# A change to a kernel

A Trainium2 kernel in raw Bass. Each change is traced through the code before it is run; then its result is given, and at the end why.

## The inputs

From the reference program:

~~~python
kernel_name = 'mk_gnn_resnorm_d4_gnn_r16_982e66'
~~~

The reference program's inputs, by name, type and shape:

~~~text
x: float32 [3125, 128]
src: int32 [103125]
dst: int32 [103125]
edge_type_3: int32 [103125]
L0_gnn_W: float32 [3, 128, 128]
L0_gnn_a_src: float32 [3, 128]
L0_gnn_a_dst: float32 [3, 128]
L0_gnn_b: float32 [3, 128]
L1_gnn_g_in: float32 [128]
L1_gnn_be_in: float32 [128]
L1_gnn_w1: float32 [128, 256]
L1_gnn_b1: float32 [256]
L1_gnn_g1: float32 [256]
L1_gnn_be1: float32 [256]
L1_gnn_w2: float32 [256, 128]
L1_gnn_b2: float32 [128]
L1_gnn_g2: float32 [128]
L1_gnn_be2: float32 [128]
L2_gnn_W: float32 [3, 128, 128]
L2_gnn_att_src: float32 [3, 4, 32]
L2_gnn_att_dst: float32 [3, 4, 32]
L2_gnn_bias: float32 [3, 128]
L2_gnn_rel_w: float32 [3]
L3_gnn_wq: float32 [128, 128]
L3_gnn_bq: float32 [128]
L3_gnn_wk: float32 [128, 128]
L3_gnn_bk: float32 [128]
L3_gnn_wv: float32 [128, 128]
L3_gnn_bv: float32 [128]
L3_gnn_wo: float32 [128, 128]
L3_gnn_bo: float32 [128]
L3_gnn_w1: float32 [128, 512]
L3_gnn_b1: float32 [512]
L3_gnn_w2: float32 [512, 128]
L3_gnn_b2: float32 [128]
L3_gnn_g1: float32 [128]
L3_gnn_be1: float32 [128]
L3_gnn_g2: float32 [128]
L3_gnn_be2: float32 [128]
~~~

## The kernel

This version passes the check below. Parts that the changes do not touch are left out, as marked.

~~~python
from contextlib import ExitStack
import concourse.bass as bass
from concourse import mybir
F32 = mybir.dt.float32
F16 = mybir.dt.float16
BF16 = mybir.dt.bfloat16
I32 = mybir.dt.int32
U32 = mybir.dt.uint32
ALU = mybir.AluOpType
ACT = mybir.ActivationFunctionType
AX = mybir.AxisListType
N = 3125
P = 125
NB = N // P
D = 128
# ... lines 16 to 18 left out
CH = P
NCH = E // CH
R = 3
DG = 5
NG = N // DG
GW = R * NB * DG
GE = GW + 1
SUB = 25
NSUB = E // SUB
ROW = CH // SUB
WIN = 2
STAGES = 3
# ... lines 31 to 47 left out
def prepare(nc, K, S):
    HEAD = 112
    CUT = 63
    SPLIT = (slice(0, HEAD), slice(HEAD, P))
    with ExitStack() as ctx:
        sb = lambda name, shape, dt: ctx.enter_context(nc.sbuf_tensor(name, shape, dt))
        ei = K.hx[:].rearrange("p b f -> p (b f)").bitcast(I32)[:, 0:3 * NCH].rearrange("p (k c) -> p k c", k=3)
        ef = K.zT[0:P, 0:3 * NCH].rearrange("p (k c) -> p k c", k=3)
        q = sb("q", [P, NCH], F32)
        q5 = sb("q5", [P, NCH], F32)
        top = sb("subtop", [P, NCH // SUB], F32)
        shared_room = sb("above", [P, 10313], F32)
        above = shared_room[:].bitcast(F16)[:, 0:NCH // SUB * NG].rearrange("p (c g) -> p c g", c=NCH // SUB)
        ones = sb("ones16", [P, P], F16)
        picked = sb("picked", [P, P, DG], F32)
        gi = sb("gi", [P, DG], I32)
        gf = sb("gf", [P, DG], F32)
        gb = sb("gb", [P, DG], F32)
        wlo = sb("wlo", [P, DG], F32)
        need = sb("need", [P, DG], F32)
# ... lines 68 to 74 stand in the diff
        ki = sb("ki", [P, GE], I32)
        pi = sb("pi", [P, PAD, 2], I32)
        wt = sb("wt", [D, 6, D], F32)
# ... lines 78 to 90 stand in the diff
                for h in SPLIT:
                    sp.dma_start(ei[h, 1], K.dst_in.rearrange("(p c) -> p c", p=P)[h]).then_inc(dst_loaded, 16)
                for k, edges in ((0, K.src_in), (2, K.typ_in)):
                    for h in SPLIT:
                        sp.dma_start(ei[h, k], edges.rearrange("(p c) -> p c", p=P)[h]).then_inc(src_loaded, 16)
                sp.dma_start(K.cols[:], K.cols_in).then_inc(consts, 16)
                sp.dma_start(K.wext[:, :, 0:D], K.w_in.rearrange("k f j -> f k j")).then_inc(consts, 16)
                sp.dma_start(K.rows[:], K.rows_in.partition_broadcast(128)).then_inc(consts, 16)
                for h in SPLIT:
                    sp.dma_start(K.x[h], K.x_in.rearrange("(b p) f -> p b f", p=P)[h]).then_inc(consts, 16)
                sp.wait_ge(keys_ready, 2)
                for h in SPLIT:
                    sp.dma_start(K.edge_keys[:].rearrange("(p c) -> p c", p=P)[h],
                                 K.keys[h].rearrange("p c k -> p (c k)")).then_inc(keys_out, 16)
                sp.wait_ge(keys_out, 32)
                for dst, src in ((K.w1[:], K.w1_in.rearrange("f (j o) -> f j o", j=2)),
# ... lines 107 to 110 left out
                    sp.dma_start(dst, src).then_inc(weights, 16)
                sp.wait_ge(consts, 80)
                sp.wait_ge(weights, 128)
            @block.gpsimd
            def _(pool):
                pool.iota(si[:], [[1, P], [P, DG]], channel_multiplier=0).then_inc(iotas, 1)
                pool.memset(K.ident[:], 0.0).then_inc(cleared, 1)
                pool.memset(K.ident16[:], 0.0).then_inc(cleared, 1)
                pool.memset(K.zeros[:], 0.0).then_inc(made, 1)
                pool.wait_ge(cleared, 2)
                for mat in (K.ident, K.ident16):
                    pool.affine_select(out=mat[:], in_=mat[:], compare_op=ALU.not_equal, fill=1.0, base=0,
                                       pattern=[[-1, 128]], channel_multiplier=1).then_inc(made, 1)
                pool.iota(gi[:], [[P, DG]], channel_multiplier=1).then_inc(iotas, 1)
# ... lines 125 to 136 stand in the diff
            def _(v):
                link = Chain(v, own)
                fs, fd, ft = ef[:, 0], ef[:, 1], ef[:, 2]
                link(v.memset(ones[:], 1.0))
                v.wait_ge(iotas, 1)
                link(v.tensor_copy(order[:], si[:]))
                v.wait_ge(dst_loaded, 32)
                link(v.tensor_copy(fd, ei[:, 1]))
                link(v.tensor_scalar(q5[:], fd, -2.0, 1.0 / DG, ALU.add, ALU.mult))
                link(v.tensor_scalar(q5[:], q5[:], ROUND, None, ALU.add))
                link(v.tensor_scalar(q5[:], q5[:], -ROUND, None, ALU.add))
                v.wait_ge(src_loaded, 64)
                v.tensor_copy(ft, ei[:, 2]).then_inc(own, 1)
                link.n += 1
# ... lines 151 to 154 left out
                v.scalar_tensor_tensor(K.keys[:, :, 0], q[:], -float(P), fs, ALU.mult, ALU.add).then_inc(keys_ready, 1)
                link(v.scalar_tensor_tensor(fd, q5[:], float(GW - DG), fd, ALU.mult, ALU.add))
                link(v.scalar_tensor_tensor(fd, ft, float(NB * DG), fd, ALU.mult, ALU.add))
                v.scalar_tensor_tensor(K.keys[:, :, 1], q[:], float(DG), fd, ALU.mult, ALU.add).then_inc(keys_ready, 1)
                link(v.tensor_reduce(top[:], q5[:].rearrange("p (c e) -> p c e", e=SUB), AX.X, ALU.max))
# ... lines 160 to 163 left out
                link(v.tensor_scalar(gb[:], gf[:], float(GW), None, ALU.mult))
                v.tensor_copy(K.group_base[:], ti[:])
                v.tensor_copy(K.iota_col[:], ki[:])
                v.tensor_copy(K.iota_pair[:], pi[:])
                v.wait_ge(made, 3)
                v.wait_ge(counted, 2)
                for n, (c0, c1) in enumerate(((0, CUT), (CUT, P))):
                    v.tensor_tensor(picked[:, c0:c1], K.ps[0:P, 5 + n, 0:(c1 - c0) * DG].rearrange("p (c j) -> p c j", j=DG),
                                    K.ident[0:P, c0:c1].unsqueeze(2).to_broadcast([P, c1 - c0, DG]),
                                    ALU.mult).then_inc(own, 1)
                link.n += 2
                v.wait_ge(own, link.n)
                link(v.tensor_reduce(wlo[:], picked[:].rearrange("p c j -> p j c"), AX.X, ALU.add))
                link(v.tensor_scalar(need[:], wlo[:], float(NSUB - WIN * ROW), None, ALU.min))
                v.tensor_copy(rows[:], need[:]).then_inc(rows_ready, 1)
                v.wait_ge(consts, 80)
# ... lines 180 to 199 stand in the diff
                v.wait_ge(relw_exp, 1)
# ... lines 201 to 219 stand in the diff
            def _(act):
                def clear(tile):
                    tile = tile.rearrange("p (n w) -> p n w", w=320)
# ... lines 223 to 228 stand in the diff
                    act.wait_ge(xturned, min(4 * n + 4, NB))
# ... lines 230 to 242 stand in the diff
                    for n, (c0, c1) in enumerate(((0, CUT), (CUT, P))):
                        ins = pe.matmul(K.ps[0:P, 5 + n, 0:(c1 - c0) * DG], ones[:], above[:, c, c0 * DG:c1 * DG],
# ... lines 245 to 255 stand in the diff
                    pe.transpose(K.ps[:, x_bank(b // 4), b % 4 * P:b % 4 * P + P], K.x[:, b], K.ident[0:P, 0:P]
                                 ).then_inc(xturned, 1)
                pe.wait_ge(filled, 27)
                pe.wait_ge(wmoved, 2)
                for k in range(6):
                    pe.matmul(K.ps[:, 7, 8 * k:8 * k + 8], wt[:, k], a[:, k], start=True, stop=True).then_inc(scored, 1)
                pe.wait_ge(wext_ready, 1)
                pe.wait_ge(rows_ready, 1)
                pe.wait_ge(xmoved, 7)
                for n, (b0, b1) in enumerate(TRIPLES):
                    if n >= 3:
                        pe.wait_ge(projv, n - 2)
# ... lines 268 to 275 stand in the diff
                            pe.transpose(K.ps[0:P, j, n * P:(n + 1) * P], win[:, j, w, :, k],
                                         K.ident[0:P, 0:P]).then_inc(turned, 1)
@phase
def count_edges(nc, K, S):
    OHS = 5
    SLOTS = 25
    STEPS = NCH // SLOTS
    HALVES = ((0, 13), (13, NB))
    ADDED = (3, 8, 13, 18, 23)
    with ExitStack() as ctx:
        sb = lambda name, shape, dt: ctx.enter_context(nc.sbuf_tensor(name, shape, dt))
        lo1 = K.lo_room[:].rearrange("p (s l w) -> p s l w", l=PAD, w=WIN)
        col1 = K.col_room
        Q = Scores(None, lambda n: S("first_" + n), 1, D + 2, K.hx, 3, like=K.first)
        ad = K.lo_room[:].bitcast(F32)[:, 0:NB * P].rearrange("p (b c) -> p b c", c=P)
        stage, total = K.stage, K.total
        lo_wide = K.lo_room[:, 0:SLOTS * PAD].rearrange("p (s l) -> p s l", l=PAD)
        (hot, counted, taken, summed, diag, wide_hot, wide_used, moved, still) = (
            S("count_" + n) for n in ("hot", "counted", "taken", "summed", "diag",
                                      "wide_hot", "wide_used", "moved", "still"))
        stored = K.stored
        with nc.Block() as block:
            @block.gpsimd
            def _(pool):
                with pool.Fori(0, NB) as i:
                    pool.wait_ge(moved, 5 * i + 7)
                    for own in [stage[0:P, bass.ds(i % STAGES, 1), r, bass.ds(i, 1), 0:P] for r in range(R)] + \
                            [total[0:P, bass.ds(i % 2, 1), bass.ds(i, 1), 0:P]]:
                        own = own.rearrange("p a h d -> p (a h) d")
                        pool.tensor_tensor(own, own, K.ident16[0:P, 0:P].unsqueeze(1), ALU.add).then_inc(diag, 1)
# ... lines 306 to 308 left out
            def _(v):
                wide = v.value_load(K.wide[0:1, 0:1], min_val=0, max_val=1)
                with v.If(wide < 1):
                    with v.Fori(0, NB) as i:
                        for b in range(P // DG):
                            v.wait_ge(counted, i * (P // DG) + b + 1)
                            if b % OHS == 0:
                                v.tensor_tensor(
                                    lo1[:, b:b + OHS], K.iota_pair[:].unsqueeze(1).to_broadcast([P, OHS, PAD, WIN]),
                                    K.window_lo[:, bass.ds(i * (P // DG) + b, OHS)].unsqueeze(2)
                                    .to_broadcast([P, OHS, PAD, WIN]), ALU.is_equal)
                            for w in range(WIN):
                                ins = v.tensor_scalar(
                                    col1[:, b % OHS * WIN + w], K.iota_col[:],
                                    K.window_col[:, bass.ds(i * (P // DG) + b, 1), w], None, ALU.is_equal)
# ... lines 324 to 346 left out
            def _(pe):
                pe.sem_inc(counted, OHS)
                pe.sem_inc(moved, 1)
                def add_up(i, n, own=True):
                    slot, q = (i % STAGES, n - 1) if own else ((i + STAGES - 1) % STAGES, 4)
                    pe.wait_ge(taken, i * (P // DG) + 5 * n + OHS)
                    pe.wait_ge(moved, 5 * i + n + 1)
                    for half, (h0, h1) in enumerate(HALVES):
                        for r in range(R):
                            ins = pe.matmul(K.ps[0:P, OHS + half, 0:(h1 - h0) * NB], K.ident16[0:P, 0:P],
                                            stage[0:P, bass.ds(slot, 1), r, h0:h1, bass.ds(25 * q, 25)]
                                            .rearrange("p a h d -> p (a h) d"), start=(r == 0), stop=(r == R - 1))
                    ins.then_inc(summed, 1)
                wide = pe.value_load(K.wide[0:1, 0:1], min_val=0, max_val=1)
                with pe.If(wide < 1):
                    with pe.Fori(0, NB) as i:
                        for b in range(P // DG):
                            s = b % OHS
                            pe.wait_ge(hot, i * (P // DG) + b + 1)
                            pe.wait_ge(taken, i * (P // DG) + b + 1)
                            for w in range(WIN):
                                ins = pe.matmul(K.ps[0:P, s, 0:GW], lo1[:, b, 0:P, w], col1[:, s * WIN + w, 0:GW],
                                                start=(w == 0), stop=(w == WIN - 1))
                            ins.then_inc(counted, 1)
                            if b in ADDED:
                                add_up(i, ADDED.index(b), own=(b != ADDED[0]))
                with pe.Else():
                    pe.sem_inc(wide_used, 1)
                    def five_groups(i):
                        for s in range(OHS):
                            pe.wait_ge(taken, i * OHS + s + 1)
                            pe.matmul(K.ps[:, s, :], K.zeros[0:P, 0:128], K.zeros[0:P], start=True, stop=True)
                            with pe.Fori(0, STEPS) as c:
                                pe.wait_ge(wide_hot, i * (OHS * STEPS) + s * STEPS + c + 1)
                                for w in range(SLOTS):
                                    ins = pe.matmul(K.ps[0:P, s, 0:GW], lo_wide[:, w, 0:P], col1[:, w, 0:GW],
                                                    start=False, stop=False, skip_group_check=True)
                                ins.then_inc(wide_used, 1)
                            pe.matmul(K.ps[:, s, 0:128], K.zeros[0:P, 0:128], K.zeros[0:P, 0:128], start=False, stop=False,
                                      skip_group_check=True).then_inc(counted, 1)
# ... lines 387 to 392 left out
                pe.wait_ge(taken, NB * (P // DG) + OHS)
                pe.sem_inc(still, 1)
                add_up(NB, 0, own=False)
                for m in range(7):
# ... lines 397 to 399 left out
                    pe.matmul(K.ps[0:P, m, 0:w], K.wext[:, 0, D + 1:D + 2].to_broadcast([D, P]),
                              K.zT[:, 500 * m:500 * m + w], start=True, stop=True).then_inc(Q.adp, 1)
            @block.scalar
            def _(act):
                act.sem_inc(taken, OHS)
                def move_total(i, n):
# ... lines 406 to 409 left out
                    for half, (h0, h1) in enumerate(HALVES):
                        ins = act.activation(total[0:P, bass.ds(slot, 1), h0:h1, 25 * q:25 * q + 25]
                                             .rearrange("p a h d -> p (a h) d"),
                                             K.ps[0:P, OHS + half, 0:(h1 - h0) * NB].rearrange("p (h d) -> p h d", d=NB),
                                             ACT.Copy)
                    ins.then_inc(moved, 1)
                with act.Fori(0, NB) as i:
                    act.wait_ge(stored, 64 * i + 64)
                    for b in range(P // DG):
                        act.wait_ge(counted, i * (P // DG) + b + 1 + OHS)
                        dst = stage[0:P, bass.ds(i % STAGES, 1), :, :, DG * b:DG * (b + 1)]
                        act.activation(dst.rearrange("p a r h d -> p (a r h) d"),
                                       K.ps[0:P, b % OHS, 0:GW].rearrange("p (x d) -> p x d", d=DG),
                                       ACT.Copy).then_inc(taken, 1)
# ... lines 424 to 427 left out
                for m in range(7):
                    n = min(4, NB - 4 * m)
                    act.wait_ge(Q.adp, m + 1)
                    act.activation(ad[:, 4 * m:4 * m + n, 0:P], K.ps[0:P, m, 0:n * P].rearrange("p (b c) -> p b c", c=P),
                                   ACT.Copy).then_inc(Q.adt, 1)
# ... lines 433 to 436 left out
            def _(sp):
                sp.sem_inc(stored, 64 * STAGES)
                with sp.Fori(0, NB) as i:
                    sp.wait_ge(diag, 4 * i + 4)
                    sp.wait_ge(stored, 64 * i + 64 * STAGES)
                    for r in range(R):
                        sp.dma_start(K.counts[r, :, bass.ds(i, 1)].rearrange("p a h d -> p (a h d)"),
                                     stage[:, bass.ds(i % STAGES, 1), r].rearrange("p a h d -> p (a h d)")).then_inc(stored, 16)
                    sp.dma_start(K.counts_all[:, bass.ds(i, 1)].rearrange("p a h d -> p (a h d)"),
                                 total[:, bass.ds(i % 2, 1)].rearrange("p a h d -> p (a h d)")).then_inc(stored, 16)
@phase
def turn_to_columns(nc, K, S, tag, src, dst):
    turned = S(tag + "_turned")
    with nc.Block() as block:
        @block.tensor
        def _(pe):
            for k in range(NB):
                pe.transpose(K.ps[:, k // 4, (k % 4) * P:(k % 4 + 1) * P], src[0:P, k, 0:D],
                             K.ident[0:P, 0:P]).then_inc(turned, 1)
        def move(eng, bank):
            eng.wait_ge(turned, min(4 * bank + 4, NB))
            w = min(4 * P, N - 4 * P * bank)
            out, got = dst[:, 4 * P * bank:4 * P * bank + w], K.ps[:, bank, 0:w]
            return out, got
        @block.vector
        def _(v):
            for bank in range(0, 7, 2):
                out, got = move(v, bank)
                v.tensor_copy(out, got)
        @block.scalar
        def _(act):
            for bank in range(1, 7, 2):
                out, got = move(act, bank)
                act.activation(out, got, ACT.Copy)
@phase
def batch_norm(nc, K, S, tag, z, out, g=None, b=None, relu=False, rows=None, bias=None):
    with ExitStack() as ctx:
        sb = lambda name, shape, dt: ctx.enter_context(nc.sbuf_tensor(tag + name, shape, dt))
# ... lines 475 to 477 left out
        own, rstd, turned, filled_v, filled_a = (S(tag + "_" + n) for n in
                                                 ("own", "rstd", "turned", "filledv", "filleda"))
        with nc.Block() as block:
            def bank(eng, m):
                eng.wait_ge(turned, min(4 * m + 4, NB))
                w = min(500, N - 500 * m)
                return z[:, 500 * m:500 * m + w], K.ps[:, m, 0:w]
            if rows is not None:
                @block.tensor
                def _(pe):
                    for k in range(NB):
                        pe.transpose(K.ps[:, k // 4, (k % 4) * P:(k % 4 + 1) * P], rows[0:P, k, 0:D],
                                     K.ident[0:P, 0:P]).then_inc(turned, 1)
            @block.vector
            def _(v):
                link = Chain(v, own)
                for m in range(7):
                    if rows is not None and m % 2 == 0:
                        dst, got = bank(v, m)
                        v.tensor_scalar(dst, got, 1.0 if bias is None else bias, None,
                                        ALU.mult if bias is None else ALU.add).then_inc(filled_v, 1)
                        v.wait_ge(filled_v, m // 2 + 1)
                    elif rows is not None:
# ... lines 501 to 517 left out
            def _(act):
                if rows is not None:
                    for m in range(1, 7, 2):
                        dst, got = bank(act, m)
                        act.activation(dst, got, ACT.Identity, bias=0.0 if bias is None else bias).then_inc(filled_a, 1)
# ... lines 523 to 528 left out
def rows_norm(nc, K, S, tag, x, cols=None, dst=None, store=None):
    PIECES = ((0, 12), (12, 20), (20, NB))
    by_act = lambda k: k < 16 or k == 24
    with ExitStack() as ctx:
        sb = lambda name, shape, dt: ctx.enter_context(nc.sbuf_tensor(tag + name, shape, dt))
# ... lines 534 to 536 left out
        summed, added, own, known, rstd, scaled, by_a, by_v, turned, stored = (S(tag + "_" + n) for n in (
            "summed", "added", "own", "known", "rstd", "scaled", "bya", "byv", "turned", "stored"))
        done_a = lambda k: sum(by_act(i) for i in range(k))
        moved_by_act = lambda m: m % 2 == 1
        with nc.Block() as block:
            @block.tensor
            def _(pe):
                if cols is not None:
                    for k in range(NB):
                        out = K.ps[0:P, k // 4, k % 4 * D:(k % 4 + 1) * D]
                        pe.transpose(out, cols[:, k * P:(k + 1) * P], K.ident[:]).then_inc(summed, 1)
                if dst is not None:
                    for k0, k1 in PIECES:
                        pe.wait_ge(by_a, done_a(k1))
                        pe.wait_ge(by_v, k1 - done_a(k1))
                        for k in range(k0, k1):
                            pe.transpose(K.ps[:, k // 4, k % 4 * P:(k % 4 + 1) * P], x[:, k], K.ident[0:P, 0:P]
                                         ).then_inc(turned, 1)
            def column_move(m):
                w = min(4 * P, N - 4 * P * m)
                return dst[:, 4 * P * m:4 * P * m + w], K.ps[:, m, 0:w]
            @block.vector
            def _(v):
# ... lines 560 to 595 left out
                if dst is not None:
                    for m in range(7):
                        if not moved_by_act(m):
                            v.wait_ge(turned, min(4 * m + 4, NB))
                            v.tensor_copy(*column_move(m))
            @block.scalar
            def _(act):
# ... lines 603 to 610 left out
                if dst is not None:
                    for m in range(7):
                        if moved_by_act(m):
                            act.wait_ge(turned, min(4 * m + 4, NB))
                            act.activation(*column_move(m), ACT.Copy)
            if store is not None:
                @block.sync
                def _(sp):
                    rows = store.rearrange("(b p) f -> p b f", p=P)
                    for k0, k1 in PIECES:
                        sp.wait_ge(by_a, done_a(k1))
                        sp.wait_ge(by_v, k1 - done_a(k1))
                        for h in (slice(0, 112), slice(112, P)):
                            sp.dma_start(rows[h, k0:k1], x[h, k0:k1]).then_inc(stored, 16)
                    sp.wait_ge(stored, 32 * len(PIECES))
class Scores:
    def __init__(self, sb, S, H, F, hx, rooms, like=None, room=None):
# ... lines 628 to 654 left out
    def project(self, pe, K, k, bank=lambda b: b % 7, banks=7, room=lambda b: None):
# ... lines 656 to 661 left out
    def move_and_exp(self, act, K, bank=lambda b: b % 7):
        for b in range(NB):
            act.wait_ge(self.proj, b + 1)
            act.activation(self.hx[:, b, 0:self.W], K.ps[0:P, bank(b), 0:self.W], ACT.Copy).then_inc(self.projv, 1)
# ... lines 666 to 673 left out
    def high(self, act, q):
        s = slice(5 * q, 5 * q + 5)
        act.wait_ge(self.vals_ready, 4 * q + 4)
        act.activation(self.parts[:, s, :, 0], self.val[:, q % self.rooms].rearrange("p b h a f -> p b h (a f)"),
                       ACT.Copy).then_inc(self.part, 1)
    def factors(self, v, link, projected=False):
# ... lines 680 to 687 left out
        v.tensor_reduce(gmax[:, 0, 0:H], a_s.rearrange("p b h -> p h b"), AX.X, ALU.max).then_inc(self.mx, 1)
        v.tensor_reduce(gmax[:, 0, H:H + 1], self.piece[:], AX.X, ALU.max).then_inc(self.mx, 1)
# ... lines 690 to 693 left out
        v.tensor_tensor(self.asg[:], a_s, G, ALU.subtract).then_inc(self.asr, 1)
# ... lines 695 to 720 left out
    def low(self, v, q):
        s = slice(5 * q, 5 * q + 5)
        v.wait_ge(self.part, q + 1)
        v.tensor_tensor(self.parts[:, s, :, 1], self.val[:, q % self.rooms].rearrange("p b h a f -> p b h (a f)"),
                        self.parts[:, s, :, 0], ALU.subtract).then_inc(self.ready, 1)
@phase
def layer_one(nc, K, S, tag, k, counts, bias, degree=False, early=False):
# ... lines 728 to 733 left out
    with ExitStack() as ctx:
        sb = lambda name, shape, dt: ctx.enter_context(nc.sbuf_tensor(tag + name, shape, dt))
# ... lines 736 to 758 left out
        (padded, mready, turns, below, masked, used, full, half, drained, root, divided, normed, turned, filled, rstd) = (
            S(tag + "_" + n) for n in ("padded", "mready", "turns", "below", "masked", "used", "full", "half", "drained",
# ... lines 761 to 766 left out
        with nc.Block() as block:
# ... lines 768 to 787 left out
            def _(act):
# ... lines 789 to 799 left out
                act.sem_inc(filled, 1)
                def fill(g):
                    act.wait_ge(turned, g + 2)
                    act.activation(K.zT[:, bass.ds(625 * g, 500)], K.ps[:, 5, 0:500], ACT.Identity, bias=bias)
                    act.activation(K.zT[:, bass.ds(625 * g + 500, 125)], K.ps[:, 6, 0:P], ACT.Identity, bias=bias
                                   ).then_inc(filled, 1)
                if early:
                    act.sem_inc(Q.part, 2)
                else:
                    Q.move_and_exp(act, K)
                    for m in range(7):
                        n = min(4, NB - 4 * m)
                        act.wait_ge(Q.adp, m + 1)
                        act.activation(ad[:, 4 * m:4 * m + n, 0:P], K.ps[0:P, m, 0:n * P].rearrange("p (b c) -> p b c", c=P),
                                       ACT.Copy).then_inc(Q.adt, 1)
# ... lines 815 to 847 left out
                act.wait_ge(filled, 6)
# ... lines 849 to 851 left out
            def _(v):
# ... lines 853 to 876 left out
                def divide(g):
# ... lines 878 to 882 left out
                    v.wait_ge(turned, g + 1)
                    v.tensor_tensor(z[:], num[:, :, 0:D], rden[:].unsqueeze(2).to_broadcast([P, 5, D]), ALU.mult
                                    ).then_inc(normed, 1)
                def statistics(g):
                    v.wait_ge(filled, g + 2)
# ... lines 888 to 949 left out
            def _(pe):
# ... lines 951 to 958 left out
                pe.sem_inc(turned, 1)
                def turn_back(g):
                    pe.wait_ge(normed, g + 1)
                    pe.wait_ge(filled, g + 1)
                    for b in range(5):
                        ins = pe.transpose(K.ps[:, 5 + b // 4, b % 4 * P:b % 4 * P + P], z[:, b], K.ident[0:P, 0:P])
                    ins.then_inc(turned, 1)
# ... lines 966 to 994 left out
def layer_heads(nc, K, S, k0):
# ... lines 996 to 1004 left out
    with ExitStack() as ctx:
        sb = lambda name, shape, dt: ctx.enter_context(nc.sbuf_tensor("rel" + name, shape, dt))
# ... lines 1007 to 1020 left out
        for r in range(R):
# ... lines 1022 to 1024 left out
            (w.adst, w.ad_landed, w.masked, w.used, w.full, w.scaled, w.drained, w.mready, w.turns, w.divided, w.added) = (
                S(f"r{r}_" + n) for n in ("adst", "ad_landed", "masked", "used", "full", "scaled", "drained", "mready",
                                          "turns", "divided", "added"))
            rel.append(w)
        with nc.Block() as block:
# ... lines 1030 to 1042 left out
            def _(sp):
                for r, w in enumerate(rel):
# ... lines 1045 to 1056 left out
                    with sp.Fori(1, 5) as g:
                        slot, first = sp.snap(g % 2), sp.snap(5 * g)
                        made, had = sp.snap(25 * g + 1), sp.snap(16 * g)
                        ready_first(sp, slot, first, made, had)
                        sp.wait_ge(used, made)
# ... lines 1062 to 1069 left out
            def _(act):
                def relation(r):
# ... lines 1072 to 1084 left out
                    for h in range(H):
                        act.wait_ge(Q.adp, h + 1)
                        act.activation(ad[:, 0, h].rearrange("p (b d) -> p b d", d=PAD)[:, :, 0:P], spread[:, h, :, 0:P],
                                       ACT.Copy).then_inc(Q.adt, 1)
# ... lines 1089 to 1094 left out
                    for s in range(NB):
# ... lines 1096 to 1098 left out
                        if s < 5:
                            b0, bank = ROUNDS[s]
                            act.wait_ge(Q.adp, 5 + s)
                            act.activation(adr[:, b0 - 5:b0 - 1, 0:P], K.ps[0:H, bank, 0:500]
                                           .rearrange("p (b c) -> p b c", c=P), ACT.Copy).then_inc(Q.adt, 1)
# ... lines 1104 to 1110 left out
            def _(v):
                def relation(r):
# ... lines 1113 to 1117 left out
                    def step(g, s):
# ... lines 1119 to 1128 left out
                        v.tensor_tensor(sel[:, s % 5, H - n:H], msk[:, s % 5, 0:n],
                                        c.unsqueeze(1).to_broadcast([P, n, 5, PAD]), ALU.min).then_inc(w.masked, 1)
# ... lines 1131 to 1139 left out
                    def drain(g):
                        for b in range(6):
# ... lines 1142 to 1145 left out
                            if b < 5:
                                v.tensor_tensor(tmp[:, b % 2].rearrange("p (x f) -> p x f", f=F),
                                                K.ps[0:P, b, 0:2 * HF].rearrange("p (x f) -> p x f", f=F),
                                                Q.c[:, bass.ds(5 * g + b, 1)].rearrange("p b h a -> p (b h a)").unsqueeze(2)
                                                .to_broadcast([P, 2 * H, F]), ALU.mult).then_inc(w.drained, 1)
# ... lines 1151 to 1160 left out
                    def divide(g):
                        v.wait_ge(w.divided, 3 * g + 2)
                        v.tensor_tensor(num[:, :, :, 0:32], num[:, :, :, 0:32],
                                        rden[:].unsqueeze(3).to_broadcast([P, 5, H, 32]), ALU.mult).then_inc(w.divided, 1)
# ... lines 1165 to 1273 left out
class Split:
# ... lines 1275 to 1279 left out
        self.own, self.greatest, self.known, self.scaling, self.part, self.ready = (S(tag + "_" + n) for n in (
            "own", "greatest", "known", "scaling", "part", "ready"))
# ... lines 1282 to 1284 left out
    def factors(self, v, link):
        m, factor = self.m, self.factor
        v.tensor_reduce(m[:, 0:1], self.piece[:], AX.X, ALU.max).then_inc(self.greatest, 1)
# ... lines 1288 to 1295 left out
    def high(self, act, q):
        s = slice(5 * q, 5 * q + 5)
        act.wait_ge(self.scaling, 1)
        act.activation(self.parts[:, s, 0, 0:D], self.val[:, s], ACT.Copy, scale=self.factor[:]).then_inc(self.part, 1)
    def low(self, v, q):
        s = slice(5 * q, 5 * q + 5)
        v.wait_ge(self.scaling, 2)
        v.wait_ge(self.part, q + 1)
        v.scalar_tensor_tensor(self.parts[:, s, 1, 0:D], self.val[:, s], self.factor[:], self.parts[:, s, 0, 0:D],
                               ALU.mult, ALU.subtract).then_inc(self.ready, 1)
@phase
def gather_rows(nc, K, S, tag, ct, parts, span, rows, terms=None):
    made, taken, used, full, drained = (S(tag + "_" + n) for n in ("made", "taken", "used", "full", "drained"))
    landed = [S(f"{tag}_landed{c}") for c in range(5)]
    with ExitStack() as ctx:
        sb = lambda name, shape, dt: ctx.enter_context(nc.sbuf_tensor(name, shape, dt))
        Q = Split(sb, S, tag, rows, parts, span)
        with nc.Block() as block:
# ... lines 1314 to 1329 left out
            def _(pe):
                if terms is None:
                    for k in range(NB):
                        pe.transpose(K.ps[0:P, k // 4, (k % 4) * D:(k % 4 + 1) * D], K.zT[:, k * P:(k + 1) * P],
                                     K.ident[:]).then_inc(made, 1)
                else:
                    for b in range(NB):
# ... lines 1337 to 1341 left out
                        ins.then_inc(made, 1)
# ... lines 1343 to 1363 left out
            def _(v):
                link = Chain(v, Q.own)
                v.sem_inc(drained, 5)
                if terms is None:
                    for bank in range(7):
                        b0, b1 = 4 * bank, min(4 * bank + 4, NB)
                        v.wait_ge(made, b1)
# ... lines 1371 to 1376 left out
                else:
                    for b in range(NB):
                        v.wait_ge(made, b + 1)
# ... lines 1380 to 1398 left out
def attend_to_keys(nc, K, S, tag, ct, parts, span, qkv, att):
# ... lines 1400 to 1404 left out
    with ExitStack() as ctx:
        sb = lambda name, shape, dt: ctx.enter_context(nc.sbuf_tensor(tag + name, shape, dt))
# ... lines 1407 to 1413 left out
        (turned, moved, used, cleared, own, mult, red, centred, exped, weighted, weighed, summed) = (
            S(tag + "_" + n) for n in ("turned", "moved", "used", "cleared", "own", "mult", "red", "centred", "exped",
                                       "weighted", "weighed", "summed"))
        made, taken, unit = (S(tag + "_" + n) for n in ("made", "taken", "unit"))
# ... lines 1418 to 1425 left out
        with nc.Block() as block:
            @block.sync
            def _(sp):
                for g in range(5):
                    sp.dma_start(ct[:, g], K.counts_all[:, 5 * g:5 * g + 5, 0:5]).then_inc(landed[g], 16)
                with sp.Fori(1, 5) as c:
                    for g in range(5):
                        sp.wait_ge(turned, 25 * c + 5 * g + 5)
# ... lines 1434 to 1445 left out
            def _(pe):
                for b in range(NB):
                    if b >= 8:
                        pe.wait_ge(taken, b - 7)
                    pe.matmul(K.ps[0:P, b % 8, 0:3 * D], K.zT[:, P * b:P * b + P], K.wqkv[:], start=True, stop=True
                              ).then_inc(made, 1)
                pe.wait_ge(cleared, 1)
# ... lines 1453 to 1455 left out
                pe.sem_inc(turned, 25)
                def turn(c, first):
                    for n in range(25 + LAG):
                        if n < 25:
# ... lines 1460 to 1466 left out
                            ins.then_inc(turned, 1)
# ... lines 1468 to 1489 left out
            def _(act):
                def move(c, n):
                    act.wait_ge(turned, 25 * c + n + 26)
                    act.wait_ge(used, 25 * c + n + 1)
                    act.activation(cT[:, n % 5, :, 0:P], T16[:, 5 + n % 3, 0:5 * PAD]
                                   .rearrange("p (b s) -> p b s", s=PAD)[:, :, 0:P], ACT.Copy).then_inc(moved, 1)
# ... lines 1496 to 1499 left out
                act.wait_ge(cleared, 1)
# ... lines 1501 to 1513 left out
            def _(v):
                v.tensor_scalar(minus[:], K.ident16[0:P, 0:P], -1.0, None, ALU.mult).then_inc(cleared, 1)
# ... lines 1516 to 1518 left out
                for b in range(NB):
                    v.wait_ge(made, b + 1)
# ... lines 1521 to 1578 left out
def linear_norm(nc, K, S, tag, outs):
    HALF = 1700
    steps = [(o, m) for o in range(len(outs)) for m in range(7)]
    cols = lambda m: slice(500 * m, min(500 * m + 500, N))
    by_act = outs[0][3] is None
    with ExitStack() as ctx:
        sb = lambda name, shape, dt: ctx.enter_context(nc.sbuf_tensor(tag + name, shape, dt))
# ... lines 1586 to 1593 left out
        with nc.Block() as block:
# ... lines 1595 to 1604 left out
            def _(act):
# ... lines 1606 to 1608 left out
                def second_half(o):
                    act.wait_ge(ready, o + 1)
                    dst = outs[o][0]
                    act.activation(dst[:, HALF:N], dst[:, HALF:N], ACT.Relu if outs[o][6] else ACT.Identity,
                                   bias=sc[:, o, 1:2], scale=sc[:, o, 0:1])
                if by_act:
                    for n, (o, m) in enumerate(steps):
                        act.wait_ge(done, n + 1)
                        dst, got = drained(n)
# ... lines 1618 to 1626 left out
            def _(v):
# ... lines 1628 to 1635 left out
                def first_half(o):
                    dst, _terms, _bias, _add, g, b, relu = outs[o]
# ... lines 1638 to 1647 left out
                for n, (o, m) in enumerate(steps):
                    if not by_act:
                        v.wait_ge(done, n + 1)
                        dst, got = drained(n)
# ... lines 1652 to 1709 left out
COL, NCOL = {}, 0
for _name, _n in COLS:
    COL[_name] = NCOL
# ... lines 1713 to 1718 left out
def build(nc, args, out):
    K = Names()
    K.src_in, K.dst_in, K.typ_in = (args[n] for n in ("src", "dst", "typ"))
    K.x_in, K.w_in, K.cols_in, K.rows_in = (args[n] for n in ("x_in", "w_in", "cols_in", "rows_in"))
    K.w1_in, K.w2_in, K.wq_in, K.wk_in = (args[n] for n in ("w1_in", "w2_in", "wq_in", "wk_in"))
    K.wv_in, K.wo_in, K.fw1_in, K.fw2_in = (args[n] for n in ("wv_in", "wo_in", "fw1_in", "fw2_in"))
    with ExitStack() as ctx:
        sb = lambda name, shape, dt: ctx.enter_context(nc.sbuf_tensor(name, shape, dt))
        S = lambda name: ctx.enter_context(nc.semaphore(name))
        col = lambda name, i=0: K.cols[:, COL[name] + i:COL[name] + i + 1]
        K.ps = ctx.enter_context(nc.psum_tensor("ps", [128, 8, 512], F32))
        K.counts = nc.dram_tensor("counts", [R, ROWS, NB, NB, PAD], F16)
        K.counts_all = nc.dram_tensor("counts_all", [ROWS, NB, NB, PAD], F16)
        K.edge_keys = nc.dram_tensor("edge_keys", [2 * E], F32)
        K.ad_rows = nc.dram_tensor("ad_rows", [4, NB, PAD], F32)
        K.x = sb("x", [P, NB, D], F32)
        K.zT = sb("zT", [D, N], F32)
        K.wext = sb("wext", [D, 6, D + 8], F32)
        K.cols = sb("cols", [D, NCOL], F32)
        K.rows = sb("rows", [128, NROW], F32)
        K.relw = sb("relw", [128, 6], F32)
        K.w1 = sb("w1", [D, 2, D], F32)
        K.w2 = sb("w2", [D, 2, D], F32)
        K.wqkv = sb("wqkv", [D, 3 * D], F32)
        K.wo = sb("wo", [D, D], F32)
        K.fw1 = sb("fw1", [D, 4, D], F32)
        K.fw2 = sb("fw2", [D, 4, D], F32)
        K.ident = sb("ident", [128, 128], F32)
        K.ident16 = sb("ident16", [128, 128], F16)
        K.zeros = sb("zeros", [ROWS, 512], BF16)
        K.dinv = sb("dinv", [P, NB], F32)
        K.dinv2 = sb("dinv2", [P, NB], F32)
        K.stored = S("stored")
        with nc.cleanup_on_exit():
# ... lines 1753 to 1757 left out
            with ExitStack() as c2:
                sb2 = lambda name, shape, dt: c2.enter_context(nc.sbuf_tensor(name, shape, dt))
# ... lines 1760 to 1778 left out
        with nc.cleanup_on_exit(), ExitStack() as c2:
            sb2 = lambda name, shape, dt: c2.enter_context(nc.sbuf_tensor(name, shape, dt))
# ... lines 1781 to 1797 left out
        with ExitStack() as c2:
            sb2 = lambda name, shape, dt: c2.enter_context(nc.sbuf_tensor(name, shape, dt))
            att = sb2("att3", [P, NB, D], F32)
# ... lines 1801 to 1819 left out
def kernel(**inputs):
# ... lines 1821 to 1835 left out
    cols = [i[k].reshape(-1, D) for k in (
# ... lines 1837 to 1851 left out
~~~

## The check

Each version is built for the chip and then run in the instruction-level simulator with its race detector on. The run must end, and the outputs must be finite and agree with the reference within bounds. A version can fail by a data race, a semaphore race, a deadlock, NaN or inf, wrong values, a read of memory that it has not written, or a refusal by the build. The simulator fills memory that was never written with NaN and refuses most reads of bytes that still belong to an earlier tile. The race detector takes semaphore waits and drains, with what follows from them, as order. Queue order serves between TensorE's matmuls and transposes, except in the row-tile case below; on another engine it does not order a compute instruction's write after an earlier compute instruction's read, whatever the distance. It also counts as data races, when nothing orders them, two engines on one PSUM bank and 32-partition quadrant, reads included; two matmuls from different row tiles of one tiling mode into one bank and quadrant; and two Pool instructions in which different Q7 cores both read or both write the same 16 partitions, the cores being counted from each operand's start partition. A wait on an engine's compute instruction covers its earlier compute instructions. Most reads of SBUF or PSUM bytes last written under another tensor's name are refused, padding included.

## Change 1, to the kernel above

~~~diff
--- before.py
+++ after.py
@@ -68,7 +68,7 @@
         rows = sb("rows_of", [P, DG], U32)
         win = shared_room[:, 0:DG * WIN * CH * 2].rearrange("p (j w e k) -> p j w e k", j=DG, w=WIN, e=CH)
         seen = sb("seen", [P, DG, WIN * CH], F16)
-        found = sb("found", [P, 4], F32)
+        found = sb("found", [P, 4 + 2 * DG], F32)
         ti = sb("ti", [P, NG], I32)
         si = sb("si", [P, NG], I32)
         order = sb("order", [P, NG], F16)
@@ -78,13 +78,18 @@
         a = sb("a", [D, 6, 8], F32)
         m = sb("relm", [128, 2], F32)
         (dst_loaded, src_loaded, weights, consts, cleared, made, iotas, own, keys_ready, keys_out, compared, counted,
-         shared, need_ready, rows_ready, gathered, based, turned, filled, wturned, wmoved, scored,
+         shared, need_ready, rows_ready, based, turned, filled, wturned, wmoved, scored,
          relw_ready, relw_exp, xturned, xmoved, wext_ready, proj, projv) = (S("prep_" + n) for n in
             ("dstin", "srcin", "weights", "consts", "cleared", "made", "iotas", "own", "keysr", "keyso", "compared",
-             "counted", "shared", "need", "rowsr", "gath", "based", "turned", "filled", "wturned",
+             "counted", "shared", "need", "rowsr", "based", "turned", "filled", "wturned",
              "wmoved", "scored", "relwr", "relwexp", "xturned", "xmoved", "wext", "proj", "projv"))
         x_bank = lambda n: 2 + n % 3
         TRIPLES = [(b, min(b + 3, NB)) for b in range(0, NB, 3)]
+        gathered = [S(f"prep_gathered{j}") for j in range(DG)]
+        def window_moves(j):
+            got = K.ps[0:P, j, 0:2 * WIN * P].rearrange("p (w k g) -> p w k g", w=WIN, k=2)
+            return [(dst[:, P * j:P * j + P].rearrange("p g w -> p w g"), got[:, :, k])
+                    for k, dst in enumerate((K.window_lo, K.window_col))]
         with nc.Block() as block:
             @block.sync
             def _(sp):
@@ -125,12 +130,26 @@
                 pool.iota(ti[:], [[GW, NG]], channel_multiplier=0).then_inc(iotas, 1)
                 pool.iota(ki[:], [[1, GE]], channel_multiplier=0).then_inc(iotas, 1)
                 pool.iota(pi[:], [[1, PAD], [0, 2]], channel_multiplier=0).then_inc(iotas, 1)
+                pool.wait_ge(consts, 80)
+                pool.memset(a[:], 0.0).then_inc(cleared, 1)
+                pool.wait_ge(cleared, 3)
+                for l in range(3):
+                    pool.tensor_copy(a[:, l, 0:2], K.cols[:, COL["a"] + 2 * l:COL["a"] + 2 * l + 2]).then_inc(filled, 1)
+                    pool.wait_ge(filled, l + 1)
+                for r in range(R):
+                    for h in range(4):
+                        part = slice(32 * h, 32 * h + 32)
+                        for side in range(2):
+                            c = COL["att"] + 2 * r + side
+                            pool.tensor_copy(a[part, 3 + r, 4 * side + h:4 * side + h + 1],
+                                             K.cols[part, c:c + 1]).then_inc(filled, 1)
+                            pool.wait_ge(filled, 3 + 8 * r + 2 * h + side + 1)
                 pool.wait_ge(rows_ready, 1)
                 pool.wait_ge(keys_out, 32)
                 for j in range(DG):
                     pool.indirect_dma_start(win[:, j].rearrange("p w e k -> p (w e k)"), None,
                                             K.edge_keys[:].rearrange("(n e) -> n e", e=2 * SUB),
-                                            bass.IndirectOffsetOnAxis(rows[:, j:j + 1], 0)).then_inc(gathered, 16)
+                                            bass.IndirectOffsetOnAxis(rows[:, j:j + 1], 0)).then_inc(gathered[j], 16)
                 pool.wait_ge(need_ready, 1)
                 pool.partition_all_reduce(found[:, 3:4], found[:, 2:3], P, bass.bass_isa.ReduceOp.add).then_inc(shared, 1)
             @block.vector
@@ -180,20 +199,6 @@
                 link(v.tensor_copy(K.relw[:, 0:3], K.rows[:, ROW_RELW:ROW_RELW + 3]))
                 link(v.tensor_reduce(m[:, 0:1], K.relw[:, 0:3], AX.X, ALU.max))
                 v.tensor_scalar(K.relw[:, 0:3], K.relw[:, 0:3], m[:, 0:1], None, ALU.subtract).then_inc(relw_ready, 1)
-                link(v.memset(a[:], 0.0))
-                for l in range(3):
-                    v.tensor_copy(a[:, l, 0:2], K.cols[:, COL["a"] + 2 * l:COL["a"] + 2 * l + 2]).then_inc(filled, 1)
-                for r in range(R):
-                    for h in range(4):
-                        part = slice(32 * h, 32 * h + 32)
-                        for side in range(2):
-                            c = COL["att"] + 2 * r + side
-                            v.tensor_copy(a[part, 3 + r, 4 * side + h:4 * side + h + 1],
-                                          K.cols[part, c:c + 1]).then_inc(filled, 1)
-                for n in range(2):
-                    v.wait_ge(wturned, 3 * n + 3)
-                    v.tensor_copy(wt[:, 3 * n:3 * n + 3], K.ps[:, n, 0:3 * D].rearrange("p (k f) -> p k f", f=D)
-                                  ).then_inc(wmoved, 1)
                 v.wait_ge(scored, 6)
                 v.tensor_copy(K.wext[:, :, D:D + 8], K.ps[:, 7, 0:48].rearrange("p (k a) -> p k a", a=8)
                               ).then_inc(wext_ready, 1)
@@ -201,19 +206,26 @@
                 link(v.tensor_reduce(m[:, 0:1], K.relw[:, 3:6], AX.X, ALU.add))
                 link(v.reciprocal(m[:, 1:2], m[:, 0:1]))
                 v.tensor_scalar(K.relw[:, 3:6], K.relw[:, 3:6], m[:, 1:2], None, ALU.mult)
-                v.wait_ge(gathered, 16 * DG)
-                cols = win.rearrange("p j w e k -> p j (w e) k")[:, :, :, 1]
-                ins = v.tensor_tensor(cols, cols, gb[:].unsqueeze(2).to_broadcast([P, DG, WIN * CH]), ALU.subtract)
-                ins.then_inc(based, 1)
-                v.wait_ge(based, 1)
-                link(v.tensor_scalar(seen[:], cols, float(GW), None, ALU.is_lt, ALU.add, accum_out=found[:, 0:1]))
-                link(v.tensor_scalar(seen[:], cols, 0.0, None, ALU.is_lt, ALU.add, accum_out=found[:, 1:2]))
+                def move_even(j):
+                    v.wait_ge(turned, 2 * WIN * (j + 1))
+                    for dst, got in window_moves(j):
+                        v.tensor_copy(dst, got)
+                for j in range(DG):
+                    v.wait_ge(gathered[j], 16)
+                    cols = win[:, j].rearrange("p w e k -> p (w e) k")[:, :, 1]
+                    v.tensor_scalar(cols, cols, gb[:, j:j + 1], None, ALU.subtract).then_inc(based, 1)
+                    v.wait_ge(based, j + 1)
+                    link(v.tensor_scalar(seen[:, j], cols, float(GW), None, ALU.is_lt, ALU.add,
+                                         accum_out=found[:, 4 + j:5 + j]))
+                    link(v.tensor_scalar(seen[:, j], cols, 0.0, None, ALU.is_lt, ALU.add,
+                                         accum_out=found[:, 4 + DG + j:5 + DG + j]))
+                    if j in (1, 3):
+                        move_even(j - 1)
+                for side in range(2):
+                    ins = v.tensor_reduce(found[:, side:side + 1], found[:, 4 + DG * side:4 + DG * side + DG], AX.X, ALU.add)
+                link(ins)
                 v.tensor_tensor(found[:, 2:3], found[:, 0:1], found[:, 1:2], ALU.subtract).then_inc(need_ready, 1)
-                for j in range(DG):
-                    v.wait_ge(turned, 2 * WIN * (j + 1))
-                    got = K.ps[0:P, j, 0:2 * WIN * P].rearrange("p (w k g) -> p w k g", w=WIN, k=2)
-                    for k, dst in enumerate((K.window_lo, K.window_col)):
-                        v.tensor_copy(dst[:, P * j:P * j + P].rearrange("p g w -> p w g"), got[:, :, k])
+                move_even(4)
                 v.wait_ge(shared, 1)
                 v.tensor_scalar(K.wide[0:1, :], found[0:1, 3:4], float(E), None, ALU.is_lt)
             @block.scalar
@@ -223,6 +235,10 @@
                     act.activation(tile, K.zeros[:, 0:320].unsqueeze(1).to_broadcast([ROWS, tile.shape[1], 320]), ACT.Copy)
                 act.wait_ge(made, 1)
                 clear(K.stage[:].rearrange("p a r h d -> p (a r h d)"))
+                for n in range(2):
+                    act.wait_ge(wturned, 3 * n + 3)
+                    act.activation(wt[:, 3 * n:3 * n + 3], K.ps[:, n, 0:3 * D].rearrange("p (k f) -> p k f", f=D),
+                                   ACT.Copy).then_inc(wmoved, 1)
                 act.wait_ge(keys_ready, 2)
                 for n in range(7):
                     w = min(4 * P, N - 4 * P * n)
@@ -230,13 +246,22 @@
                     act.activation(K.zT[:, 4 * P * n:4 * P * n + w], K.ps[:, x_bank(n), 0:w], ACT.Copy).then_inc(xmoved, 1)
                 act.wait_ge(relw_ready, 1)
                 act.activation(K.relw[:, 3:6], K.relw[:, 0:3], ACT.Exp).then_inc(relw_exp, 1)
-                clear(K.total[:].rearrange("p a h d -> p (a h d)"))
                 for n, (b0, b1) in enumerate(TRIPLES):
                     act.wait_ge(proj, b1)
                     act.activation(K.hx[:, b0:b1, 0:D + 2], K.ps[0:P, 5 + n % 3, 0:(b1 - b0) * (D + 2)]
                                    .rearrange("p (b f) -> p b f", f=D + 2), ACT.Copy).then_inc(projv, 1)
+                for j in (1, 3):
+                    act.wait_ge(turned, 2 * WIN * (j + 1))
+                    for dst, got in window_moves(j):
+                        act.activation(dst, got, ACT.Copy)
+                clear(K.total[:].rearrange("p a h d -> p (a h d)"))
             @block.tensor
             def _(pe):
+                pe.wait_ge(made, 3)
+                pe.wait_ge(consts, 80)
+                for k in range(6):
+                    pe.transpose(K.ps[:, k // 3, (k % 3) * D:(k % 3 + 1) * D], K.wext[:, k, 0:D],
+                                 K.ident[:]).then_inc(wturned, 1)
                 pe.wait_ge(own, 1)
                 for c in range(NCH // SUB):
                     pe.wait_ge(compared, c + 1)
@@ -245,11 +270,6 @@
                                         start=(c == 0), stop=(c == NCH // SUB - 1))
                         if c == NCH // SUB - 1:
                             ins.then_inc(counted, 1)
-                pe.wait_ge(made, 3)
-                pe.wait_ge(consts, 80)
-                for k in range(6):
-                    pe.transpose(K.ps[:, k // 3, (k % 3) * D:(k % 3 + 1) * D], K.wext[:, k, 0:D],
-                                 K.ident[:]).then_inc(wturned, 1)
                 for b in range(NB):
                     if b % 4 == 0 and b >= 12:
                         pe.wait_ge(xmoved, b // 4 - 2)
@@ -268,8 +288,8 @@
                     for b in range(b0, b1):
                         pe.matmul(K.ps[0:P, 5 + n % 3, (b - b0) * (D + 2):(b - b0 + 1) * (D + 2)], K.zT[:, P * b:P * b + P],
                                   K.wext[:, 0, 0:D + 2], start=True, stop=True).then_inc(proj, 1)
-                pe.wait_ge(based, 1)
                 for j in range(DG):
+                    pe.wait_ge(based, j + 1)
                     for w in range(WIN):
                         for k in range(2):
                             n = 2 * w + k
~~~

### Trace

1. The diff, in its order.
   - `found` grows from 4 to 14 F32 columns.
   - `gathered` leaves the semaphore tuple and becomes five semaphores. `window_moves(j)` is added: it reads bank j and writes columns P*j.. of `window_lo` and `window_col`.
   - Pool fills `a` (`cleared`, `filled`), and each gather increments its own `gathered[j]`.
   - Vector loses the fill of `a` and the `wt` copies. Its basing, counting and moves become a loop over j.
   - ACT gains the `wt` copies (banks 0, 1) and the window moves for j=1,3. `clear(K.total)` goes last.
   - PE does the `wext` transposes first, and waits for `based` per j.

2. Names. The removed `gathered` stood between `rows_ready` and `based`; the removed `"gath"` stood between `"rowsr"` and `"based"`. The two lists still pair. The five new semaphores replace one, a net gain of four. `found` grows 40 bytes per partition. Its highest index is 4+5+4=13, inside 14.

3. Pool's fill of `a`. `cleared` reaches 2 from the identity memsets, and the wait for 2 is passed before `memset(a)` makes it 3. `K.cols` is loaded by one of the five `consts` DMAs: cols, w, rows and two x pieces, 5*16=80, which is the value waited for.
   Could different Q7 cores write the same partitions of `a`? Yes by shape: a copy starting at partition 32 uses core 0 on 32..47, while the memset and the first three copies use core 2 there. The Trainium skill, on the GPSIMD engine, says successive Pool instructions are not a barrier between cores, so waits are needed.
   `wait_ge(cleared, 3)` follows the memset. The l copies wait for 1, 2, 3. For r=0,h=0,side=0 the wait is 4; for r=1,h=2,side=0 it is 3+8+4+0+1=16; for the last, 3+16+6+1+1=27. The copies completed by then are 4, 16 and 27. Each copy is finished before the next, so reads of `K.cols` by different cores are ordered too. All operands are in SBUF, legal for Pool.
   PE's `filled` wait for 27 is the full count.

4. The weight transposes. PE waits `made` 3 (zeros and two affine_selects) and `consts` 80, then writes bank 0 for k=0..2 and bank 1 for k=3..5. ACT waits `wturned` 3, reads bank 0, waits 6, reads bank 1. While PE writes bank 1, ACT can only be on bank 0, so no collision. The counting matmuls use banks 5 and 6.
   `wt` is written wholly by ACT, and PE waits `wmoved` 2 before scoring, which orders those writes. Banks 0 and 1 are next written by the window transposes, later in PE order than that same wait. Closed.

5. Could the new waits form a cycle? PE's first waits depend on SP and Pool only. ACT's `wturned` waits depend on those transposes only. Pool's `consts` wait depends on SP, which issues those loads before its `keys_ready` wait. Vector reaches `scored` after `rows_ready`; scoring needs Pool's `filled`, ACT's `wmoved` and the x transposes, and ACT's x moves need `keys_ready`, given earlier by Vector. No cycle.

6. The removed block on Vector held `link(v.memset(a[:], 0.0))`, whose wait also covered earlier Vector work. What relied on it? `tensor_reduce(m[:, 0:1], K.relw[:, 3:6])` overwrites `m[:, 0:1]`, read by the subtract that increments `relw_ready`. Queue order would not serve. ACT waits `relw_ready`, then increments `relw_exp`, and Vector's `wait_ge(relw_exp, 1)` stands before the reduce. The write after read is ordered through ACT.

7. Gathers and basing. Each `gathered[j]` has one DMA of 16 and one wait for 16, so no other DMA can meet that wait. Slot j is 500 F32 of `shared_room`; basing slot 0 while gather 1 lands touches disjoint bytes. The room's earlier use as `above` ended before `counted` 2, behind `rows_ready`.
   `cols` is [P, 250] at stride two, and `gb[:, j:j+1]` is a per-partition scalar from SBUF. At j=0, `based` becomes 1 and is waited; at j=2, 3; at j=4, 5. The two `seen[:, j]` writes are separated by the first `link`, whose class body is left out; the existing uses, such as successive `q5` in-place operations, show it ordering same-engine work.
   The accumulators write `found` columns 4..8 and 9..13. The two reductions read those written columns, F32. Only the second is linked; waiting on it covers the first, as a wait on an engine's compute instruction covers its earlier compute instructions. Then columns 0 and 1 are read. Pool reads column 2 after `need_ready`.

8. PE reads `win[:, j]` after `based` j+1. Vector had waited `gathered[j]` before that increment, so both key halves are present: k=0 by the DMA, k=1 by the subtraction. Vector's `seen` reads at the same time are only reads.

9. Window transposes and moves. Each j adds four to `turned`: 4, 8, 12, 16, 20. Vector waits 4 inside j=1, 12 inside j=3, and 20 at the end; ACT waits 8 and 16. Is Vector stuck at j=1? The wait for 4 needs `based` 1 and finished projections. Projections need `projv` from ACT, whose moves come before its `turned` waits. At j=3 the wait for 12 needs `based` 3, already given. ACT's wait for 16 needs `based` 4, given before `move_even(2)`. No cycle.
   Each bank j is read only after its four transposes, by one engine, and PE has moved to another bank. Banks 2 to 4, formerly for x, are free through `xmoved` 7; bank 7 through `wext_ready`. The PSUM skill page makes reader against writer on one bank and quadrant an error; none meets here.
   Destinations for different j are disjoint column ranges. ACT reading PSUM and writing SBUF with a three-dimensional view is legal.

10. `clear(K.total)` at the end. No printed line in `prepare` reads `total`; its consumers stand in `count_edges`, after this Block. Zeros were waited by `made` 1. The layout lines for `total` and the windows are left out; nothing printed makes them share bytes.

11. Weighing: no fault was found. The riskiest new accesses are the Pool copies on 32-partition slices, closed by the `filled` wait after each, and the `m` overwrite, closed by `relw_exp`. The forecast is that the version passes, with the unseen `Chain` and allocations as remaining doubt.

Verdict before the run: it passes the check (chance of passing: 88 in 100).

### Result

The version passed the check.

## Why change 1 passed

A near version failed with a data race:

~~~text
RaceCondition: Serialization hazard (Pool instruction with Q7 core 2 reading SBUF partitions 32-47 then Pool instruction with Q7 core 0 reading SBUF partitions 32-47): the earlier instruction is Pool instruction #19 and engine Pool is only synchronized with Pool instructions through #16 when the current instruction issues; two Q7 cores both reading, or both writing, the same 16 SBUF partitions at the same time can corrupt data and hang the Pool engine (seen on trn2 hardware). Make the Pool engine wait for the earlier instruction's completion before it issues the current one.
Earlier instruction:
[cut]
~~~

From that version to this one:

~~~diff
--- before.py
+++ after.py
@@ -136,4 +136,5 @@
                 for l in range(3):
                     pool.tensor_copy(a[:, l, 0:2], K.cols[:, COL["a"] + 2 * l:COL["a"] + 2 * l + 2]).then_inc(filled, 1)
+                    pool.wait_ge(filled, l + 1)
                 for r in range(R):
                     for h in range(4):
@@ -143,4 +144,5 @@
                             pool.tensor_copy(a[part, 3 + r, 4 * side + h:4 * side + h + 1],
                                              K.cols[part, c:c + 1]).then_inc(filled, 1)
+                            pool.wait_ge(filled, 3 + 8 * r + 2 * h + side + 1)
                 pool.wait_ge(rows_ready, 1)
                 pool.wait_ge(keys_out, 32)
~~~

The riskiest edit is the fill of `a`, moved from Vector to Pool. The copies of `K.cols[:, ...]` start at partition 0, so core 2 reads partitions 32-47. A later copy with `part = slice(32 * h, 32 * h + 32)` at h=1 starts at partition 32, and there core 0 reads 32-47. The deciding rule is in the check and the message: two Q7 cores must not both read or both write the same 16 partitions unordered. The GPSIMD skill page supports it, since consecutive Pool instructions are no barrier between cores.

The near version had neither wait inside these loops. Its message names core 2, then core 0, on partitions 32-47, with Pool synchronized only through #16 and the earlier reader being #19. That fits the memset, covered by `pool.wait_ge(cleared, 3)`, followed by three unordered copies. The pair is likely the l=2 copy and the first h=1 copy.

`pool.wait_ge(filled, l + 1)` makes the l copies finish first. `pool.wait_ge(filled, 3 + 8 * r + 2 * h + side + 1)` makes each slice copy finish too, ending at 3+16+6+1+1=27. Keeping only the first of the two waits was not run.

On a chip. No chip run of this version is shown, and a pass in the simulator leaves that open.

The trace in hindsight. The forecast was right. Step 3 decided it: it asked whether different cores meet on partitions 32..47 of `a` and `K.cols`, and closed that with the `filled` waits. Its values 4, 16 and 27 recount correctly, and the near version failed at just this place. Step 7 rested on the left-out body of `Chain`, inferred from other uses of `link`; step 10 rested on the left-out layout of `total` and the windows. The pass settles both doubts for the simulator: no race showed between the `seen[:, j]` accumulations, nor around the late `clear(K.total)`.

To carry over. When small fills move from Vector to Pool, count the Q7 cores from each operand's start partition and check for a completion wait between a full-height copy and a later slice that starts at partition 32 or above, reads of a shared source included.
